# A change to a kernel

A Trainium2 kernel in raw Bass. Each change is traced through the code before it is run; then its result is given, and at the end why.

## The inputs

From the reference program:

~~~python
kernel_name = 'mk_adj_resnorm_d2_adj_r2_90fb25'
~~~

The reference program's inputs, by name, type and shape:

~~~text
x: float32 [64, 128, 128]
adj: float32 [128, 128]
L0_gnn_Wg0: float32 [128, 128]
L0_gnn_bg0: float32 [128]
L0_gnn_Wg1: float32 [128, 128]
L0_gnn_bg1: float32 [128]
L0_gnn_Wih: float32 [4, 512, 128]
L0_gnn_Whh: float32 [4, 512, 128]
L0_gnn_bih: float32 [4, 512]
L0_gnn_bhh: float32 [4, 512]
L1_gnn_W: float32 [128, 384]
~~~

## The kernel

This version passes the check below. Parts that the changes do not touch are left out, as marked.

~~~python
from contextlib import ExitStack
import concourse.bass as bass
from concourse import mybir
ALU = mybir.AluOpType
ACT = mybir.ActivationFunctionType
AX_X = mybir.AxisListType.X
F32 = mybir.dt.float32
F32R = mybir.dt.float32r
BF16 = mybir.dt.bfloat16
BATCH, STEPS, DIM = 64, 128, 128
P = 128
GB = 4
GROUPS = BATCH // GB
HEADS = 4
HEAD_DIM = DIM // HEADS
MAX_SKIP = 4
EPS = 1e-5
MASKED = -1e30
# ... lines 19 to 26 stand in the diff
    return (GATE_I, GATE_G, GATE_O) if step == 0 else (GATE_I, GATE_G, GATE_F, GATE_O)
class Jobs:
    def __init__(self, p, jobs_before, gates_before, later_before):
        self.p, self.jobs0, self.gates0, self.later0 = p, jobs_before, gates_before, later_before
# ... lines 31 to 33 left out
    def job(self, pair, step, side):
        return pair * self.jobs_per_pair + (self.jobs0 + 2 * step + side)
    def gates(self, pair, step, side):
        own = 3 * side if step == 0 else 6 + 8 * (step - 1) + 4 * side
        return pair * self.gates_per_pair + (self.gates0 + own)
    def later(self, pair, step, side):
        return pair * self.later_per_pair + (self.later0 + 2 * (step - 1) + side)
    def after(self):
        return (self.job(PAIRS[self.p], 0, 0), self.gates(PAIRS[self.p], 0, 0),
# ... lines 43 to 49 stand in the diff
def gates_before_last(p, step, side):
    if side == 1:
        return len(gates_of(step))
    return len(gates_of(step - 1 if step > 0 else p - 1))
def reach(engine, semaphore, count):
    if not isinstance(count, int) or count > 0:
        engine.wait_ge(semaphore, count)
def build(nc, x, adj, Wg0, bg0, Wg1, bg1, Wih, Whh, bih, bhh, Wqkv, out):
    x_groups = x.rearrange("(g b) t d -> g t b d", b=GB)
    out_groups = out.rearrange("(g b) t d -> g t b d", b=GB)
    with ExitStack() as ctx:
        def sem(name):
            return ctx.enter_context(nc.semaphore(name))
        def sb(stack, name, shape, dtype=F32):
            return stack.enter_context(nc.sbuf_tensor(name, shape, dtype))
        bank = ctx.enter_context(nc.psum_tensor("bank", [P, 8, 512], F32))
        ident = sb(ctx, "ident", [P, P])
# ... lines 67 to 69 left out
        xr = [sb(ctx, f"xr{q}", [P, GB, DIM]) for q in range(2)]
        state = sb(ctx, "state", [P, STEPS, BATCH])
        lstm_mem = ExitStack()
        state_hi = sb(lstm_mem, "state_hi", [P, STEPS, BATCH], F32R)
        state_lo = sb(lstm_mem, "state_lo", [P, STEPS, BATCH], F32R)
        wih_hi = sb(lstm_mem, "wih_hi", [P, MAX_SKIP, 4, P], F32R)
        wih_lo = sb(lstm_mem, "wih_lo", [P, MAX_SKIP, 4, P], F32R)
        whh_hi = sb(lstm_mem, "whh_hi", [P, MAX_SKIP, 4, P], F32R)
        whh_lo = sb(lstm_mem, "whh_lo", [P, MAX_SKIP, 4, P], F32R)
        gate_bias = sb(lstm_mem, "gate_bias", [P, 4 * MAX_SKIP])
        gcn_mem = ExitStack()
        adj_nat = sb(gcn_mem, "adj_nat", [P, P])
        adjT = sb(gcn_mem, "adjT", [P, P])
        wg0 = sb(gcn_mem, "wg0", [P, DIM])
        wg1 = sb(gcn_mem, "wg1", [P, DIM])
        bg0_rows = sb(gcn_mem, "bg0_rows", [P, DIM])
        bg1_rows = sb(gcn_mem, "bg1_rows", [P, DIM])
        bias0 = sb(gcn_mem, "bias0", [P, 1, DIM])
        bias1 = sb(gcn_mem, "bias1", [P, 1, P])
        wih_raw = sb(gcn_mem, "wih_raw", [P, MAX_SKIP, 4, P])
        whh_raw = sb(gcn_mem, "whh_raw", [P, MAX_SKIP, 4, P])
        b_raw = sb(gcn_mem, "b_raw", [4 * MAX_SKIP, 2, P])
        b_sum = sb(gcn_mem, "b_sum", [4 * MAX_SKIP, P])
        ax = [sb(gcn_mem, f"ax{q}", [P, GB * STEPS]) for q in range(2)]
# ... lines 94 to 100 stand in the diff
        gate = [[sb(step_mem, f"gate{q}{k}", [P, N]) for k in QUARTERS] for q in range(2)]
        in_cell = [sb(step_mem, f"in_cell{q}", [P, N]) for q in range(2)]
        cell = [sb(step_mem, f"cell{q}", [P, N]) for q in range(2)]
# ... lines 104 to 117 left out
        kT = [sb(attn_mem, f"kT{q}", [P, GB, STEPS]) for q in range(2)]
# ... lines 119 to 138 left out
        half_made, var1_done, var2_done = sem("half_made"), sem("var1_done"), sem("var2_done")
        adj_in, gcn_weights_in, lstm_weights_in = sem("adj_in"), sem("gcn_weights_in"), sem("lstm_weights_in")
        qkv_weights_in = sem("qkv_weights_in")
        x_in = [sem(f"x_in{q}") for q in range(2)]
        zeroed, ident_made, ident_bf_made = sem("zeroed"), sem("ident_made"), sem("ident_bf_made")
        prep_pe, prep_act, prep_dve = sem("prep_pe"), sem("prep_act"), sem("prep_dve")
        mask_made = sem("mask_made")
        ax_mm, ax_copied, xw_mm, pre0_done, h0_done = (sem(s) for s in ("ax_mm", "ax_copied", "xw_mm", "pre0_done", "h0_done"))
        ah_mm, ah_copied, hw_mm, pre1_done, hi1_done, lo1_done = (
# ... lines 148 to 153 stand in the diff
            sem(s) for s in ("cell_done", "tanh_done", "hid_done", "hid_hi_done", "job_done"))
        hg_done, hgT_mm, y_done, bn1_done, mv1_done, rstd1_done, x1_done, x1_kept = (
            sem(s) for s in ("hg_done", "hgT_mm", "y_done", "bn1_done", "mv1_done", "rstd1_done", "x1_done", "x1_kept"))
        x1T_mm, x1T_done, q_mm, qT_done, k_mm, kT_done, v_mm, v_done = (
            sem(s) for s in ("x1T_mm", "x1T_done", "q_mm", "qT_done", "k_mm", "kT_done", "v_mm", "v_done"))
        k_zeroed = sem("k_zeroed")
        k_in = [sem(f"k_in{q}") for q in range(2)]
        oT_done, o_mm, rden_done, scaled_done, z_done, bn2_done, mv2_done, rstd2_done, res_done = (
            sem(s) for s in ("oT_done", "o_mm", "rden_done", "scaled_done", "z_done", "bn2_done", "mv2_done", "rstd2_done", "res_done"))
        stored = [sem(f"stored{q}") for q in range(2)]
        s_mm, max_done, exp_done, pT_mm, pT_done, pv_mm = (
            sem(s) for s in ("s_mm", "max_done", "exp_done", "pT_mm", "pT_done", "pv_mm"))
        QUADS = 2 * MAX_SKIP - 1
        quads = [(wih_raw, wih_hi, wih_lo, p) for p in range(MAX_SKIP)] + \
                [(whh_raw, whh_hi, whh_lo, p) for p in range(1, MAX_SKIP)]
        def columns(buffer, p):
            return buffer[:, 0:CHUNK[p] * BATCH].rearrange("k (w b) -> k w b", b=BATCH)
        def window(buffer, p, pair, step, side):
            part = buffer[:, 0:WINDOWS[p] * p, :].rearrange("k (w s) b -> k w s b", s=p)
# ... lines 173 to 197 stand in the diff
            return not isinstance(g, int) or 0 <= g < GROUPS
        block = ctx.enter_context(nc.Block())
        @block.sync
        def _(sp):
            sp.dma_start(adj_nat[:], adj).then_inc(adj_in, 16)
            def load_x(g, q):
                reach(sp, ax_mm, g - 1)
                sp.dma_start(xr[q][:], x_groups[g]).then_inc(x_in[q], 16)
            load_x(0, 0)
            sp.dma_start(wg0[:], Wg0).then_inc(gcn_weights_in, 16)
            sp.dma_start(bg0_rows[:], bg0.partition_broadcast(P)).then_inc(gcn_weights_in, 16)
            sp.dma_start(bg1_rows[:], bg1.partition_broadcast(P)).then_inc(gcn_weights_in, 16)
            sp.dma_start(wg1[:], Wg1).then_inc(gcn_weights_in, 16)
# ... lines 211 to 214 left out
            def piece_loads(g, q):
                if exists(g + 2):
                    if isinstance(g, int) and g < 0:
                        sp.wait_ge(ax_mm, GROUPS)
# ... lines 219 to 234 left out
            def body(g, q):
                piece_loads(g, q)
                piece_keys(g, q)
                piece_store(g, q)
# ... lines 239 to 242 left out
        def _(pool):
# ... lines 244 to 253 left out
            def body(g, q):
                if exists(g + 2):
                    reach(pool, hgT_mm, g + 1)
                    b0 = (g + 2) * GB
                    pool.tensor_copy(hg[q][:], state[:, :, bass.ds(b0, GB)].rearrange("k t b -> k b t")).then_inc(hg_done, 1)
                if exists(g - 2):
                    pool.wait_ge(mv2_done, g - 1)
                    pool.tensor_tensor(var2[q][:], mv2[q][:, :, 1], eps[:], ALU.add).then_inc(var2_done, 1)
                    pool.wait_ge(var2_done, g - 1)
                    pool.tensor_tensor(rstd2[q][:], var2[q][:], minus_half[:], ALU.pow).then_inc(rstd2_done, 1)
                if exists(g + 2):
                    pool.wait_ge(mv1_done, g + 3)
                    reach(pool, x1_done, (g + 1) * GB)
                    pool.tensor_tensor(var1[q][:], mv1[q][:, :, 1], eps[:], ALU.add).then_inc(var1_done, 1)
                    pool.wait_ge(var1_done, g + 3)
                    pool.tensor_tensor(rstd1[q][:], var1[q][:], minus_half[:], ALU.pow).then_inc(rstd1_done, 1)
                    pool.wait_ge(x1_done, (g + 3) * GB)
                    pool.tensor_copy(x1_all[:, bass.ds(b0, GB), :], x1[q][:]).then_inc(x1_kept, 1)
            attention_schedule(pool, body)
        @block.tensor
        def _(pe):
            pe.wait_ge(ident_made, 1)
            pe.wait_ge(adj_in, 16)
            pe.transpose(bank[:, 0, 0:P], adj_nat[:], ident[:]).then_inc(prep_pe, 1)
            pe.wait_ge(prep_act, 1)
            pe.wait_ge(gcn_weights_in, 64)
# ... lines 280 to 352 stand in the diff
                outs = {k: columns(bank[:, side * 4 + k, :], p) for k in gates}
                for k in gates:
                    mm = product(outs[k], p, k, wih_hi, wih_lo, x_hi, x_lo, True, step == 0)
                    if step == 0:
                        mm.then_inc(gate_mm, 1)
                if step > 0:
                    pe.wait_ge(job_done, JOBS[p].job(pair, step, side) - 1)
                    for k in gates:
                        product(outs[k], p, k, whh_hi, whh_lo, columns(hid_hi[side], p), columns(hid_lo[side], p),
                                False, True).then_inc(gate_mm, 1)
            lstm_schedule(pe, before, job)
            def piece_hgT(g, q):
# ... lines 365 to 368 left out
                for b in range(GB):
                    mm = pe.transpose(bank[:, HG_BANK, b * P:(b + 1) * P], hg[q][:, b, :], ident[:])
                mm.then_inc(hgT_mm, 1)
            def piece_x1T(g, q):
# ... lines 373 to 375 left out
                for b in range(GB):
                    mm = pe.transpose(bank[:, HG_BANK, b * P:(b + 1) * P], x1[q][:, b, :], ident[:])
                mm.then_inc(x1T_mm, 1)
            def piece_qk(g, q):
# ... lines 380 to 387 left out
                pe.matmul(bank[:, K_BANK, :], wqkv[:, DIM:2 * DIM], x1T[q][:], start=True, stop=True).then_inc(k_mm, 1)
            def piece_v(g, q):
                if not exists(g):
                    return
                pe.wait_ge(qT_done, g + 1)
                for b in range(GB):
                    mm = pe.matmul(bank[:, Q_BANK, b * P:(b + 1) * P], x1T[q][:, b * P:(b + 1) * P],
                                   wqkv[:, 2 * DIM:3 * DIM], start=True, stop=True)
                mm.then_inc(v_mm, 1)
            def piece_o(g, q):
                if not exists(g):
                    return
                pe.wait_ge(oT_done, g + 1)
                reach(pe, kT_done, g + 2 if not isinstance(g, int) else min(g + 2, GROUPS))
                for b in range(GB):
                    mm = pe.transpose(bank[:, K_BANK, b * P:(b + 1) * P], oT[q][:, b * P:(b + 1) * P], ident[:])
                mm.then_inc(o_mm, 1)
            def scores(g, q, b):
                if not exists(g):
                    return
                n = g * GB + b
                if b == 0:
                    pe.wait_ge(k_in[q], g * 32 + (64 - 32 * q))
                reach(pe, exp_done, n - 1)
                if isinstance(g, int) and g == 0 and b == 0:
                    pe.wait_ge(mask_made, 1)
                    pe.wait_ge(ident_bf_made, 1)
                out_bank = bank[:, S_BANK[b % 2], :].rearrange("i (h j) -> i h j", h=HEADS)
                pe.matmul(out_bank, qT[q][:, b * P:(b + 1) * P], k_diag[q][:, b, :, :], start=True, stop=False)
                pe.matmul(out_bank, ident_bf[:], mask[:].to_broadcast([P, HEADS, P]), start=False, stop=True).then_inc(s_mm, 1)
            def turn_probs(g, b):
                if not exists(g):
                    return
                n = g * GB + b
                pe.wait_ge(exp_done, n + 1)
                reach(pe, pT_done, n - 1)
                for h in range(HEADS):
                    mm = pe.transpose(bank[:, PT_BANK[b % 2], h * P:(h + 1) * P], probs[b % 2][:, h, :], ident[:])
                mm.then_inc(pT_mm, 1)
            def values(g, q, b):
                if not exists(g):
                    return
                n = g * GB + b
                pe.wait_ge(pT_done, n + 1)
                if b == 0:
                    pe.wait_ge(v_done, g + 1)
                    reach(pe, oT_done, g)
                for h in range(HEADS):
                    rows = slice(h * HEAD_DIM, (h + 1) * HEAD_DIM)
                    mm = pe.matmul(bank[rows, O_BANK, b * P:(b + 1) * P], v[q][:, b, rows], probsT[b % 2][:, h, :],
                                   start=True, stop=True)
                mm.then_inc(pv_mm, 1)
# ... lines 440 to 461 stand in the diff
            act.dma_start(wih_raw[:], Wih.rearrange("p (q r) k -> r p q k", r=P)).then_inc(lstm_weights_in, 16)
            act.dma_start(whh_raw[:], Whh.rearrange("p (q r) k -> r p q k", r=P)).then_inc(lstm_weights_in, 16)
            act.dma_start(b_raw[:, 0, :], bih.rearrange("p (q r) -> (p q) r", r=P)).then_inc(lstm_weights_in, 16)
            act.dma_start(b_raw[:, 1, :], bhh.rearrange("p (q r) -> (p q) r", r=P)).then_inc(lstm_weights_in, 16)
            act.dma_start(wqkv[:], Wqkv).then_inc(qkv_weights_in, 16)
            act.wait_ge(prep_pe, 1)
# ... lines 468 to 514 stand in the diff
                    act.wait_ge(gate_mm, before + (n + 1))
                    act.activation(columns(gate[side][k], p), columns(bank[:, side * 4 + k, :], p), GATE_FUNCTION[k],
                                   bias=gate_bias[:, 4 * (p - 1) + k:4 * (p - 1) + k + 1]).then_inc(gate_done, 1)
                act.wait_ge(cell_done, JOBS[p].job(pair, step, side) + 1)
                act.activation(columns(cell_tanh[side], p), columns(cell[side], p), ACT.Tanh).then_inc(tanh_done, 1)
            lstm_schedule(act, lambda p: None, job)
            def copy_x1T(g, q):
# ... lines 522 to 524 left out
                reach(act, v_mm, g - 1)
                act.copy(x1T[q][:], bank[:, HG_BANK, :]).then_inc(x1T_done, 1)
            def copy_qT(g, q):
                if not exists(g):
                    return
# ... lines 530 to 535 stand in the diff
                n = g * GB + b
                act.wait_ge(max_done, n + 1)
                reach(act, pT_mm, n - 1)
                if b == 0:
                    reach(act, rden_done, g - 1)
                for h in range(HEADS):
                    e = act.activation(probs[b % 2][:, h, :], bank[:, S_BANK[b % 2], h * P:(h + 1) * P], ACT.Exp,
                                       bias=neg_max[b % 2][:, h:h + 1], accum_out=den[q][:, b * HEADS + h:b * HEADS + h + 1])
                e.then_inc(exp_done, 1)
            def copy_pT(g, b):
                if not exists(g):
                    return
                n = g * GB + b
                act.wait_ge(pT_mm, n + 1)
                reach(act, pv_mm, n - 1)
                act.copy(probsT[b % 2][:], bank[:, PT_BANK[b % 2], :].rearrange("j (h i) -> j h i", h=HEADS)).then_inc(pT_done, 1)
# ... lines 552 to 566 stand in the diff
            dve.wait_ge(adj_in, 16)
            dve.tensor_scalar(mask[:, 0, :], adj_nat[:], 0.0, MASKED, ALU.is_equal, ALU.mult).then_inc(mask_made, 1)
            dve.wait_ge(prep_pe, 3)
            dve.tensor_copy(bias0[:, 0, :], bank[:, 1, 0:P]).then_inc(prep_dve, 1)
            dve.tensor_copy(bias1[:, 0, :], bank[:, 3, 0:P]).then_inc(prep_dve, 1)
            dve.wait_ge(prep_dve, 2)
# ... lines 573 to 612 stand in the diff
                c = columns(cell[side], p)
                dve.wait_ge(gate_done, g0 + 2)
                if step == 0:
                    dve.tensor_tensor(c, i_, g_, ALU.mult).then_inc(cell_done, 1)
                else:
                    m = JOBS[p].later(pair, step, side)
                    new = columns(in_cell[side], p)
                    dve.tensor_tensor(new, i_, g_, ALU.mult).then_inc(in_cell_done, 1)
                    dve.wait_ge(gate_done, g0 + 3)
                    dve.tensor_tensor(c, f_, c, ALU.mult).then_inc(kept_done, 1)
# ... lines 623 to 625 left out
                if step == p - 1:
                    full, hi, lo = (window(s, p, pair, step, side) for s in (state, state_hi, state_lo))
                else:
                    full, hi, lo = (columns(s[side], p) for s in (hid, hid_hi, hid_lo))
                dve.wait_ge(tanh_done, j + 1)
                dve.tensor_tensor(full, o_, columns(cell_tanh[side], p), ALU.mult).then_inc(hid_done, 1)
                dve.wait_ge(hid_done, j + 1)
                dve.tensor_copy(hi, full).then_inc(hid_hi_done, 1)
# ... lines 634 to 657 left out
            def residual1(g, q):
# ... lines 659 to 661 left out
                dve.wait_ge(x_in[q], g * 8 + (16 - 8 * q) + 16 * (GROUPS // 2))
# ... lines 663 to 667 left out
            def norm1(g, q):
                if not exists(g):
                    return
                dve.wait_ge(rstd1_done, g + 1)
                reach(dve, x1_kept, g - 1)
                reach(dve, x1T_mm, g - 1)
# ... lines 674 to 685 stand in the diff
                dve.wait_ge(v_mm, g + 1)
                reach(dve, pv_mm, (g - 1) * GB)
                dve.tensor_copy(v[q][:], bank[:, Q_BANK, :].rearrange("t (b d) -> t b d", b=GB)).then_inc(v_done, 1)
            def copy_oT(g, q):
# ... lines 690 to 702 stand in the diff
                    return
                dve.wait_ge(o_mm, g + 1)
                dve.wait_ge(rden_done, g + 1)
                dve.tensor_tensor(z[q][:].rearrange("t b (h d) -> t (b h) d", h=HEADS),
                                  bank[:, K_BANK, :].rearrange("t (c d) -> t c d", d=HEAD_DIM),
                                  rden[q][:].to_broadcast([P, GB * HEADS, HEAD_DIM]), ALU.mult).then_inc(scaled_done, 1)
                dve.wait_ge(scaled_done, g + 1)
                dve.wait_ge(x1_kept, g + 1)
                dve.tensor_tensor(z[q][:], z[q][:], x1_all[:, bass.ds(g * GB, GB), :], ALU.add).then_inc(z_done, 1)
                dve.wait_ge(z_done, g + 1)
                partial_stats(z[q], stats2[q], bn2_done)
            def norm2(g, q):
# ... lines 715 to 721 stand in the diff
                last.then_inc(res_done, 1)
            def body(g, q):
                r = (q + 1) % 2
                maximum(g, 0)
                reciprocal(g - 1, r)
                residual2(g - 2, q)
# ... lines 728 to 742 stand in the diff
           "L0_gnn_bih", "L0_gnn_bhh", "L1_gnn_W")
def kernel(**inputs):
# ... lines 745 to 757 left out
~~~

## The check

Each version is built for the chip and then run in the instruction-level simulator with its race detector on. The run must end, and the outputs must be finite and agree with the reference within bounds. A version can fail by a data race, a semaphore race, a deadlock, NaN or inf, wrong values, a read of memory that it has not written, or a refusal by the build. The simulator fills memory that was never written with NaN and refuses most reads of bytes that still belong to an earlier tile. The race detector takes semaphore waits and drains, with what follows from them, as order. Queue order serves between TensorE's matmuls and transposes, except in the row-tile case below; on another engine it does not order a compute instruction's write after an earlier compute instruction's read, whatever the distance. It also counts as data races, when nothing orders them, two engines on one PSUM bank and 32-partition quadrant, reads included; two matmuls from different row tiles of one tiling mode into one bank and quadrant; and two Pool instructions in which different Q7 cores both read or both write the same 16 partitions, the cores being counted from each operand's start partition. A wait on an engine's compute instruction covers its earlier compute instructions. Most reads of SBUF or PSUM bytes last written under another tensor's name are refused, padding included.

## Change 1, to the kernel above

~~~diff
--- before.py
+++ after.py
@@ -19,8 +19,8 @@
 QUARTERS = (0, 1, 2, 3)
 GATE_I, GATE_F, GATE_G, GATE_O = QUARTERS
 GATE_FUNCTION = {GATE_I: ACT.Sigmoid, GATE_F: ACT.Sigmoid, GATE_G: ACT.Tanh, GATE_O: ACT.Sigmoid}
-WINDOWS = {p: STEPS // p for p in range(1, MAX_SKIP + 1)}
-CHUNK = {1: 8, 2: 8, 3: 7, 4: 8}
+WINDOWS = {p: STEPS // p for p in range(2, MAX_SKIP + 1)}
+CHUNK = {2: 8, 3: 7, 4: 8}
 PAIRS = {p: WINDOWS[p] // CHUNK[p] // 2 for p in CHUNK}
 assert all(PAIRS[p] * 2 * CHUNK[p] == WINDOWS[p] for p in CHUNK)
 def gates_of(step):
@@ -43,7 +43,7 @@
                 PAIRS[self.p] * self.later_per_pair + self.later0)
 JOBS = {}
 _counts = (0, 0, 0)
-for _p in range(1, MAX_SKIP + 1):
+for _p in range(2, MAX_SKIP + 1):
     JOBS[_p] = Jobs(_p, *_counts)
     _counts = JOBS[_p].after()
 ALL_JOBS = _counts[0]
@@ -94,7 +94,12 @@
         pre0 = [sb(gcn_mem, f"pre0{q}", [P, GB, DIM]) for q in range(2)]
         h0 = [sb(gcn_mem, f"h0{q}", [P, GB, DIM]) for q in range(2)]
         ah = [sb(gcn_mem, f"ah{q}", [P, GB * STEPS]) for q in range(2)]
-        pre1 = [sb(gcn_mem, f"pre1{q}", [P, GB, STEPS]) for q in range(2)]
+        pre1 = [sb(gcn_mem, f"pre1{q}", [P, GB * STEPS]) for q in range(2)]
+        h1_hi = [sb(gcn_mem, f"h1_hi{q}", [P, GB * STEPS], F32R) for q in range(2)]
+        h1_lo = [sb(gcn_mem, f"h1_lo{q}", [P, GB * STEPS], F32R) for q in range(2)]
+        gate1 = [[sb(gcn_mem, f"gate1{q}{k}", [P, GB * STEPS]) for k in range(3)] for q in range(2)]
+        cell1 = [sb(gcn_mem, f"cell1{q}", [P, GB * STEPS]) for q in range(2)]
+        cell1_tanh = [sb(gcn_mem, f"cell1_tanh{q}", [P, GB * STEPS]) for q in range(2)]
         gcn_mem.close()
         step_mem = ExitStack()
         N = 512
@@ -148,6 +153,8 @@
             sem(s) for s in ("ah_mm", "ah_copied", "hw_mm", "pre1_done", "hi1_done", "lo1_done"))
         wT_mm, w_hi_done, w_lo_done = sem("wT_mm"), sem("w_hi_done"), sem("w_lo_done")
         bias_sum, bias_mm, bias_done = sem("bias_sum"), sem("bias_mm"), sem("bias_done")
+        gate1_mm, gate1_done, cell1_done, tanh1_done, hid1_done, hid1_hi_done, pass1_done = (
+            sem(s) for s in ("gate1_mm", "gate1_done", "cell1_done", "tanh1_done", "hid1_done", "hid1_hi_done", "pass1_done"))
         gate_mm, gate_done = sem("gate_mm"), sem("gate_done")
         in_cell_done, kept_done = sem("in_cell_done"), sem("kept_done")
         cell_done, tanh_done, hid_done, hid_hi_done, job_done = (
@@ -173,25 +180,38 @@
             return part[:, bass.ds(pair * (2 * CHUNK[p]) + side * CHUNK[p], CHUNK[p]), step, :]
         HG_BANK, Q_BANK, K_BANK, O_BANK = 0, 1, 2, 3
         S_BANK, PT_BANK = (4, 5), (6, 7)
+        AX_BANK, XW_BANK, AH_BANK, HW_BANK, GATE1_BANK, W_BANK = 0, 1, 2, 3, (4, 5, 6), 7
+        def graph_schedule(engine, body):
+            for g in range(4):
+                body(g, g % 2)
+            with engine.Fori(0, (GROUPS - 4) // 2) as i:
+                for side in range(2):
+                    body(i * 2 + (4 + side), side)
+            for g in range(GROUPS, GROUPS + 2):
+                body(g, g % 2)
+        def weight_quads(g):
+            if not isinstance(g, int) or g > 3:
+                return ()
+            return ((0,), (1, 2), (3, 4), (5, 6))[g]
         def lstm_schedule(engine, before, job):
-            first = [(0, 0), (0, 1)]
-            for p in range(1, MAX_SKIP + 1):
+            for p in range(2, MAX_SKIP + 1):
                 before(p)
                 start = 0
-                if p == 1:
-                    for step, side in first:
-                        job(p, 0, step, side, True)
+                if p == 2:
+                    for step in range(p):
+                        for side in range(2):
+                            job(p, 0, step, side)
                     start = 1
                 with engine.Fori(start, PAIRS[p]) as pair:
                     for step in range(p):
                         for side in range(2):
-                            job(p, pair, step, side, False)
+                            job(p, pair, step, side)
         def attention_schedule(engine, body):
-            for g in range(-2, 2):
+            for g in range(-2, 4):
                 body(g, g % 2)
-            with engine.Fori(0, (GROUPS - 4) // 2) as i:
+            with engine.Fori(0, (GROUPS - 6) // 2) as i:
                 for side in range(2):
-                    body(i * 2 + (2 + side), side)
+                    body(i * 2 + (4 + side), side)
             for g in range(GROUPS - 2, GROUPS + 2):
                 body(g, g % 2)
         def exists(g):
@@ -280,73 +300,81 @@
             pe.matmul(bank[:, 1, 0:P], adjT[:], bg0_rows[:], start=True, stop=True).then_inc(prep_pe, 1)
             pe.matmul(bank[:, 3, 0:P], bg1_rows[:], adjT[:], start=True, stop=True).then_inc(prep_pe, 1)
             pe.wait_ge(prep_dve, 2)
-            def first(g, q):
-                pe.wait_ge(x_in[q], g * 8 + (16 - 8 * q))
-                reach(pe, ax_copied, g - 1)
-                for b in range(GB):
-                    mm = pe.matmul(bank[:, q, b * P:(b + 1) * P], xr[q][:, b, :], adjT[:], start=True, stop=True)
-                mm.then_inc(ax_mm, 1)
-            def second_adj(g, q):
-                pe.wait_ge(h0_done, g + 1)
-                reach(pe, ah_copied, g - 1)
-                for b in range(GB):
-                    mm = pe.matmul(bank[:, 4 + q, b * P:(b + 1) * P], h0[q][:, b, :], adjT[:], start=True, stop=True)
-                mm.then_inc(ah_mm, 1)
-            def first_w(g, q):
-                pe.wait_ge(ax_copied, g + 1)
-                reach(pe, pre0_done, g - 1)
-                for b in range(GB):
-                    mm = pe.matmul(bank[:, 2 + q, b * P:(b + 1) * P], ax[q][:, b * P:(b + 1) * P], wg0[:], start=True, stop=True)
-                mm.then_inc(xw_mm, 1)
-            def second_w(g, q):
-                pe.wait_ge(ah_copied, g + 1)
-                reach(pe, pre1_done, g - 1)
-                pe.matmul(bank[:, 6 + q, :], wg1[:], ah[q][:], start=True, stop=True).then_inc(hw_mm, 1)
-            first(0, 0)
-            first_w(0, 0)
-            def later_first(g, q):
-                first(g, q)
-            def later_second(g, q):
-                second_adj(g, q)
-                first_w(g + 1, (q + 1) % 2)
-                second_w(g, q)
-            for g in (1, 2):
-                later_first(g, g % 2)
-                later_second(g - 1, (g - 1) % 2)
-            with pe.Fori(0, (GROUPS - 4) // 2) as i:
-                for side in range(2):
-                    later_first(i * 2 + (3 + side), (3 + side) % 2)
-                    later_second(i * 2 + (2 + side), side)
-            later_first(GROUPS - 1, (GROUPS - 1) % 2)
-            later_second(GROUPS - 2, (GROUPS - 2) % 2)
-            second_adj(GROUPS - 1, (GROUPS - 1) % 2)
-            second_w(GROUPS - 1, (GROUPS - 1) % 2)
-            pe.wait_ge(lstm_weights_in, 16 * 4)
-            pe.wait_ge(ax_copied, GROUPS)
-            for n, (raw, _, _, p) in enumerate(quads):
-                reach(pe, w_lo_done, n - 1)
-                for k in QUARTERS:
-                    mm = pe.transpose(bank[:, n % 2, k * P:(k + 1) * P], raw[:, p, k, :], ident[:])
-                mm.then_inc(wT_mm, 1)
-            pe.wait_ge(bias_sum, 1)
-            pe.wait_ge(pre0_done, GROUPS)
-            pe.transpose(bank[:, 2, 0:4 * MAX_SKIP], b_sum[:], ident[0:4 * MAX_SKIP, 0:4 * MAX_SKIP]).then_inc(bias_mm, 1)
-            def before(p):
-                if p == 1:
-                    pe.wait_ge(w_lo_done, QUADS)
-                    pe.wait_ge(w_hi_done, QUADS)
-                    pe.wait_ge(bias_done, 1)
-                    pe.wait_ge(lo1_done, GROUPS)
-                    pe.wait_ge(hi1_done, GROUPS)
-                else:
-                    pe.wait_ge(job_done, JOBS[p].jobs0 - 2)
-                    pe.wait_ge(gate_done, JOBS[p].gates0 - gates_before_last(p - 1, 0, 0))
             def product(out_bank, p, k, hi, lo, x_hi, x_lo, first, last):
                 pe.matmul(out_bank, lo[:, p - 1, k, :], x_hi, start=first, stop=False)
                 pe.matmul(out_bank, hi[:, p - 1, k, :], x_lo, start=False, stop=False)
                 return pe.matmul(out_bank, hi[:, p - 1, k, :], x_hi, start=False, stop=last)
-            def job(p, pair, step, side, early):
-                if not early:
+            def adj_x(g, q):
+                if not exists(g):
+                    return
+                pe.wait_ge(x_in[q], g * 8 + (16 - 8 * q))
+                reach(pe, ax_copied, g)
+                for b in range(GB):
+                    mm = pe.matmul(bank[:, AX_BANK, b * P:(b + 1) * P], xr[q][:, b, :], adjT[:], start=True, stop=True)
+                mm.then_inc(ax_mm, 1)
+            def adj_h(g, q):
+                if not exists(g):
+                    return
+                pe.wait_ge(h0_done, g + 1)
+                reach(pe, ah_copied, g)
+                for b in range(GB):
+                    mm = pe.matmul(bank[:, AH_BANK, b * P:(b + 1) * P], h0[q][:, b, :], adjT[:], start=True, stop=True)
+                mm.then_inc(ah_mm, 1)
+            def times_wg0(g, q):
+                if not exists(g):
+                    return
+                pe.wait_ge(ax_copied, g + 1)
+                reach(pe, pre0_done, g)
+                for b in range(GB):
+                    mm = pe.matmul(bank[:, XW_BANK, b * P:(b + 1) * P], ax[q][:, b * P:(b + 1) * P], wg0[:], start=True, stop=True)
+                mm.then_inc(xw_mm, 1)
+            def times_wg1(g, q):
+                if not exists(g):
+                    return
+                pe.wait_ge(ah_copied, g + 1)
+                reach(pe, pre1_done, g)
+                pe.matmul(bank[:, HW_BANK, :], wg1[:], ah[q][:], start=True, stop=True).then_inc(hw_mm, 1)
+            def pass1_gates(g, q):
+                if not exists(g):
+                    return
+                if isinstance(g, int) and g == 0:
+                    pe.wait_ge(w_lo_done, 1)
+                    pe.wait_ge(bias_done, 1)
+                pe.wait_ge(lo1_done, g + 1)
+                reach(pe, gate1_done, g * 3)
+                for n, k in enumerate(gates_of(0)):
+                    product(bank[:, GATE1_BANK[n], :], 1, k, wih_hi, wih_lo, h1_hi[q][:], h1_lo[q][:], True,
+                            True).then_inc(gate1_mm, 1)
+            def turn_weights(g):
+                for n in weight_quads(g):
+                    raw, p = quads[n][0], quads[n][3]
+                    if n == 0:
+                        pe.wait_ge(lstm_weights_in, 16 * 4)
+                        pe.wait_ge(bias_sum, 1)
+                        pe.transpose(bank[:, W_BANK, 0:4 * MAX_SKIP], b_sum[:],
+                                     ident[0:4 * MAX_SKIP, 0:4 * MAX_SKIP]).then_inc(bias_mm, 1)
+                        pe.wait_ge(bias_done, 1)
+                    reach(pe, w_lo_done, n)
+                    for k in QUARTERS:
+                        mm = pe.transpose(bank[:, W_BANK, k * P:(k + 1) * P], raw[:, p, k, :], ident[:])
+                    mm.then_inc(wT_mm, 1)
+            def graph_body(g, q):
+                r = (q + 1) % 2
+                adj_x(g, q)
+                adj_h(g - 1, r)
+                turn_weights(g)
+                times_wg0(g, q)
+                times_wg1(g - 1, r)
+                pass1_gates(g - 2, q)
+            graph_schedule(pe, graph_body)
+            def before(p):
+                if p == 2:
+                    pe.wait_ge(w_lo_done, QUADS)
+                    pe.wait_ge(pass1_done, GROUPS)
+                else:
+                    pe.wait_ge(job_done, JOBS[p].jobs0 - 2)
+            def job(p, pair, step, side):
+                if not (isinstance(pair, int) and step == 0):
                     pe.wait_ge(gate_done, JOBS[p].gates(pair, step, side) - gates_before_last(p, step, side))
                 x_hi, x_lo = (window(s, p, pair, step, side) for s in (state_hi, state_lo))
                 gates = gates_of(step)
@@ -440,22 +468,22 @@
             def body(g, q):
                 r = (q + 1) % 2
                 scores(g, q, 0)
+                turn_probs(g - 1, 2)
                 piece_x1T(g + 1, r)
+                values(g - 1, r, 1)
+                scores(g, q, 1)
                 turn_probs(g - 1, 3)
-                values(g - 1, r, 2)
-                scores(g, q, 1)
                 piece_hgT(g + 2, q)
                 piece_qk(g + 1, r)
+                values(g - 1, r, 2)
+                scores(g, q, 2)
                 turn_probs(g, 0)
+                piece_v(g + 1, r)
                 values(g - 1, r, 3)
-                scores(g, q, 2)
-                piece_v(g + 1, r)
+                scores(g, q, 3)
                 turn_probs(g, 1)
+                piece_o(g - 1, r)
                 values(g, q, 0)
-                scores(g, q, 3)
-                piece_o(g - 1, r)
-                turn_probs(g, 2)
-                values(g, q, 1)
             attention_schedule(pe, body)
         @block.scalar
         def _(act):
@@ -468,47 +496,65 @@
             act.copy(adjT[:], bank[:, 0, 0:P]).then_inc(prep_act, 1)
             act.wait_ge(ident_made, 1)
             act.copy(ident_bf[:], ident[:]).then_inc(ident_bf_made, 1)
-            def first(g, q):
+            def copy_ax(g, q):
+                if not exists(g):
+                    return
                 act.wait_ge(ax_mm, g + 1)
                 reach(act, xw_mm, g - 1)
-                act.copy(ax[q][:], bank[:, q, :]).then_inc(ax_copied, 1)
+                act.copy(ax[q][:], bank[:, AX_BANK, :]).then_inc(ax_copied, 1)
             def relu0(g, q):
+                if not exists(g):
+                    return
                 act.wait_ge(pre0_done, g + 1)
                 reach(act, ah_mm, g - 1)
                 act.activation(h0[q][:], pre0[q][:], ACT.Relu).then_inc(h0_done, 1)
-            def second_copy(g, q):
+            def copy_ah(g, q):
+                if not exists(g):
+                    return
                 act.wait_ge(ah_mm, g + 1)
                 reach(act, hw_mm, g - 1)
-                act.copy(ah[q][:], bank[:, 4 + q, :]).then_inc(ah_copied, 1)
+                act.copy(ah[q][:], bank[:, AH_BANK, :]).then_inc(ah_copied, 1)
             def relu1(g, q):
+                if not exists(g):
+                    return
                 act.wait_ge(pre1_done, g + 1)
-                act.activation(state_hi[:, :, bass.ds(g * GB, GB)].rearrange("k t b -> k b t"), pre1[q][:],
-                               ACT.Relu).then_inc(hi1_done, 1)
-            first(0, 0)
-            relu0(0, 0)
-            def second(g, q):
-                second_copy(g, q)
-                relu0(g + 1, (q + 1) % 2)
-                relu1(g, q)
-            for g in (1, 2):
-                first(g, g % 2)
-                second(g - 1, (g - 1) % 2)
-            with act.Fori(0, (GROUPS - 4) // 2) as i:
-                for side in range(2):
-                    first(i * 2 + (3 + side), (3 + side) % 2)
-                    second(i * 2 + (2 + side), side)
-            first(GROUPS - 1, (GROUPS - 1) % 2)
-            second(GROUPS - 2, (GROUPS - 2) % 2)
-            second_copy(GROUPS - 1, (GROUPS - 1) % 2)
-            relu1(GROUPS - 1, (GROUPS - 1) % 2)
-            for n, (_, hi, _, p) in enumerate(quads):
-                act.wait_ge(wT_mm, n + 1)
-                act.copy(hi[:, p, :, :], bank[:, n % 2, :].rearrange("k (q r) -> k q r", q=4)).then_inc(w_hi_done, 1)
-            act.wait_ge(bias_mm, 1)
-            act.copy(gate_bias[:], bank[:, 2, 0:4 * MAX_SKIP]).then_inc(bias_done, 1)
-            act.wait_ge(bias_done, 1)
-            def job(p, pair, step, side, early):
-                if not early:
+                reach(act, gate1_mm, (g - 1) * 3)
+                act.activation(h1_hi[q][:], pre1[q][:], ACT.Relu).then_inc(hi1_done, 1)
+            def pass1_gates(g, q):
+                if not exists(g):
+                    return
+                reach(act, hid1_done, g - 1)
+                for n, k in enumerate(gates_of(0)):
+                    act.wait_ge(gate1_mm, g * 3 + (n + 1))
+                    act.activation(gate1[q][n][:], bank[:, GATE1_BANK[n], :], GATE_FUNCTION[k],
+                                   bias=gate_bias[:, k:k + 1]).then_inc(gate1_done, 1)
+            def pass1_tanh(g, q):
+                if not exists(g):
+                    return
+                act.wait_ge(cell1_done, g + 1)
+                act.activation(cell1_tanh[q][:], cell1[q][:], ACT.Tanh).then_inc(tanh1_done, 1)
+            def split_weights(g):
+                for n in weight_quads(g):
+                    hi, p = quads[n][1], quads[n][3]
+                    if n == 0:
+                        act.wait_ge(bias_mm, 1)
+                        act.copy(gate_bias[:], bank[:, W_BANK, 0:4 * MAX_SKIP]).then_inc(bias_done, 1)
+                        act.wait_ge(bias_done, 1)
+                    act.wait_ge(wT_mm, n + 1)
+                    act.copy(hi[:, p, :, :], bank[:, W_BANK, :].rearrange("k (q r) -> k q r", q=4)).then_inc(w_hi_done, 1)
+            def graph_body(g, q):
+                r = (q + 1) % 2
+                pass1_tanh(g - 3, r)
+                copy_ax(g, q)
+                copy_ah(g - 1, r)
+                split_weights(g)
+                relu0(g, q)
+                relu1(g - 1, r)
+                pass1_gates(g - 2, q)
+            graph_schedule(act, graph_body)
+            pass1_tanh(GROUPS - 1, (GROUPS - 1) % 2)
+            def job(p, pair, step, side):
+                if not (isinstance(pair, int) and step == 0):
                     act.wait_ge(job_done, JOBS[p].job(pair, step, side) - 1)
                 before = JOBS[p].gates(pair, step, side)
                 for n, k in enumerate(gates_of(step)):
@@ -530,6 +576,12 @@
                 act.wait_ge(q_mm, g + 1)
                 reach(act, s_mm, (g - 1) * GB)
                 act.mul(qT[q][:], bank[:, Q_BANK, :], HEAD_DIM ** -0.5).then_inc(qT_done, 1)
+            def copy_kT(g, q):
+                if not exists(g):
+                    return
+                act.wait_ge(k_mm, g + 1)
+                reach(act, k_in[q], g * 32 - 32 * q)
+                act.copy(kT[q][:], bank[:, K_BANK, :].rearrange("k (b t) -> k b t", b=GB)).then_inc(kT_done, 1)
             def exponentials(g, q, b):
                 if not exists(g):
                     return
@@ -552,15 +604,16 @@
             def body(g, q):
                 r = (q + 1) % 2
                 exponentials(g, q, 0)
+                copy_pT(g - 1, 2)
                 copy_x1T(g + 1, r)
+                exponentials(g, q, 1)
                 copy_pT(g - 1, 3)
-                exponentials(g, q, 1)
                 copy_qT(g + 1, r)
+                copy_kT(g + 1, r)
+                exponentials(g, q, 2)
                 copy_pT(g, 0)
-                exponentials(g, q, 2)
+                exponentials(g, q, 3)
                 copy_pT(g, 1)
-                exponentials(g, q, 3)
-                copy_pT(g, 2)
             attention_schedule(act, body)
         @block.vector
         def _(dve):
@@ -573,40 +626,72 @@
             dve.wait_ge(lstm_weights_in, 16 * 4)
             dve.tensor_tensor(b_sum[:], b_raw[:, 0, :], b_raw[:, 1, :], ALU.add).then_inc(bias_sum, 1)
             def add0(g, q):
+                if not exists(g):
+                    return
                 dve.wait_ge(xw_mm, g + 1)
                 reach(dve, h0_done, g - 1)
-                dve.tensor_tensor(pre0[q][:], bank[:, 2 + q, :].rearrange("t (b d) -> t b d", b=GB),
+                dve.tensor_tensor(pre0[q][:], bank[:, XW_BANK, :].rearrange("t (b d) -> t b d", b=GB),
                                   bias0[:].to_broadcast([P, GB, DIM]), ALU.add).then_inc(pre0_done, 1)
             def add1(g, q):
+                if not exists(g):
+                    return
                 dve.wait_ge(hw_mm, g + 1)
                 reach(dve, lo1_done, g - 1)
-                dve.tensor_tensor(pre1[q][:], bank[:, 6 + q, :].rearrange("k (b t) -> k b t", b=GB),
+                dve.tensor_tensor(pre1[q][:].rearrange("k (b t) -> k b t", b=GB),
+                                  bank[:, HW_BANK, :].rearrange("k (b t) -> k b t", b=GB),
                                   bias1[:].to_broadcast([P, GB, STEPS]), ALU.add).then_inc(pre1_done, 1)
             def low1(g, q):
+                if not exists(g):
+                    return
                 dve.wait_ge(hi1_done, g + 1)
-                columns_of_group = bass.ds(g * GB, GB)
-                dve.scalar_tensor_tensor(out=state_lo[:, :, columns_of_group].rearrange("k t b -> k b t"), in0=pre1[q][:],
-                                         scalar=0.0,
-                                         in1=state_hi[:, :, columns_of_group].rearrange("k t b -> k b t").bitcast(F32),
+                dve.scalar_tensor_tensor(out=h1_lo[q][:], in0=pre1[q][:], scalar=0.0, in1=h1_hi[q][:].bitcast(F32),
                                          op0=ALU.max, op1=ALU.subtract).then_inc(lo1_done, 1)
-            add0(0, 0)
-            def second(g, q):
-                add0(g + 1, (q + 1) % 2)
-                add1(g, q)
-                low1(g, q)
-            for g in (1, 2):
-                second(g - 1, (g - 1) % 2)
-            with dve.Fori(0, (GROUPS - 4) // 2) as i:
-                for side in range(2):
-                    second(i * 2 + (2 + side), side)
-            second(GROUPS - 2, (GROUPS - 2) % 2)
-            add1(GROUPS - 1, (GROUPS - 1) % 2)
-            low1(GROUPS - 1, (GROUPS - 1) % 2)
-            for n, (_, hi, lo, p) in enumerate(quads):
-                dve.wait_ge(w_hi_done, n + 1)
-                dve.tensor_tensor(lo[:, p, :, :], bank[:, n % 2, :].rearrange("k (q r) -> k q r", q=4),
-                                  hi[:, p, :, :].bitcast(F32), ALU.subtract).then_inc(w_lo_done, 1)
-            def job(p, pair, step, side, early):
+            def pass1_cell(g, q):
+                if not exists(g):
+                    return
+                dve.wait_ge(gate1_done, g * 3 + 2)
+                reach(dve, tanh1_done, g - 1)
+                dve.tensor_tensor(cell1[q][:], gate1[q][0][:], gate1[q][1][:], ALU.mult).then_inc(cell1_done, 1)
+            def group_states(buffer, g):
+                return buffer[:, :, bass.ds(g * GB, GB)].rearrange("k t b -> k b t")
+            def pass1_hidden(g, q):
+                if not exists(g):
+                    return
+                dve.wait_ge(tanh1_done, g + 1)
+                dve.wait_ge(gate1_done, g * 3 + 3)
+                dve.tensor_tensor(group_states(state, g), gate1[q][2][:].rearrange("k (b t) -> k b t", b=GB),
+                                  cell1_tanh[q][:].rearrange("k (b t) -> k b t", b=GB), ALU.mult).then_inc(hid1_done, 1)
+            def pass1_hi(g, q):
+                if not exists(g):
+                    return
+                dve.wait_ge(hid1_done, g + 1)
+                dve.tensor_copy(group_states(state_hi, g), group_states(state, g)).then_inc(hid1_hi_done, 1)
+            def pass1_lo(g, q):
+                if not exists(g):
+                    return
+                dve.wait_ge(hid1_hi_done, g + 1)
+                dve.tensor_tensor(group_states(state_lo, g), group_states(state, g), group_states(state_hi, g).bitcast(F32),
+                                  ALU.subtract).then_inc(pass1_done, 1)
+            def split_weights(g):
+                for n in weight_quads(g):
+                    _, hi, lo, p = quads[n]
+                    dve.wait_ge(w_hi_done, n + 1)
+                    dve.tensor_tensor(lo[:, p, :, :], bank[:, W_BANK, :].rearrange("k (q r) -> k q r", q=4),
+                                      hi[:, p, :, :].bitcast(F32), ALU.subtract).then_inc(w_lo_done, 1)
+            def graph_body(g, q):
+                r = (q + 1) % 2
+                pass1_hidden(g - 3, r)
+                pass1_hi(g - 3, r)
+                split_weights(g)
+                add0(g, q)
+                pass1_lo(g - 3, r)
+                add1(g - 1, r)
+                low1(g - 1, r)
+                pass1_cell(g - 2, q)
+            graph_schedule(dve, graph_body)
+            for piece in (pass1_hidden, pass1_hi, pass1_lo):
+                piece(GROUPS - 1, (GROUPS - 1) % 2)
+            def job(p, pair, step, side):
                 j = JOBS[p].job(pair, step, side)
                 g0 = JOBS[p].gates(pair, step, side)
                 i_, f_, g_, o_ = (columns(gate[side][k], p) for k in QUARTERS)
@@ -674,12 +759,6 @@
                 for b in range(GB):
                     dve.tensor_scalar(x1[q][:, b, :], y[q][:, b, :], mv1[q][:, b, 0:1], rstd1[q][:, b:b + 1],
                                       ALU.subtract, ALU.mult).then_inc(x1_done, 1)
-            def copy_kT(g, q):
-                if not exists(g):
-                    return
-                dve.wait_ge(k_mm, g + 1)
-                reach(dve, k_in[q], (g - 1) * 32 + 32 * (1 - q) if not isinstance(g, int) else 64 * (g // 2))
-                dve.tensor_copy(kT[q][:], bank[:, K_BANK, :].rearrange("k (b t) -> k b t", b=GB)).then_inc(kT_done, 1)
             def copy_v(g, q):
                 if not exists(g):
                     return
@@ -690,13 +769,11 @@
                 if not exists(g):
                     return
                 dve.wait_ge(pv_mm, (g + 1) * GB)
-                reach(dve, o_mm, g - 1)
                 dve.tensor_copy(oT[q][:], bank[:, O_BANK, :]).then_inc(oT_done, 1)
             def reciprocal(g, q):
                 if not exists(g):
                     return
                 dve.wait_ge(exp_done, (g + 1) * GB)
-                reach(dve, scaled_done, g - 1)
                 dve.reciprocal(rden[q][:, :, 0], den[q][:]).then_inc(rden_done, 1)
             def residual2(g, q):
                 if not exists(g):
@@ -715,7 +792,7 @@
                 if not exists(g):
                     return
                 dve.wait_ge(rstd2_done, g + 1)
-                reach(dve, stored[q], (g - 1) * 8 + 8 * (1 - q) if not isinstance(g, int) else 16 * (g // 2))
+                reach(dve, stored[q], g * 8 - 8 * q)
                 for b in range(GB):
                     last = dve.tensor_scalar(res[q][:, b, :], z[q][:, b, :], mv2[q][:, b, 0:1], rstd2[q][:, b:b + 1],
                                              ALU.subtract, ALU.mult)
@@ -728,15 +805,14 @@
                 stats_ready(g - 2, bn2_done)
                 maximum(g, 1)
                 mean_var(g - 2, stats2[q], mv2[q], mv2_done)
-                copy_kT(g + 1, r)
                 residual1(g + 2, q)
                 stats_ready(g + 2, bn1_done)
                 maximum(g, 2)
                 mean_var(g + 2, stats1[q], mv1[q], mv1_done)
                 norm2(g - 2, q)
-                copy_oT(g - 1, r)
                 maximum(g, 3)
                 copy_v(g + 1, r)
+                copy_oT(g - 1, r)
                 norm1(g + 2, q)
             attention_schedule(dve, body)
 _INPUTS = ("x", "adj", "L0_gnn_Wg0", "L0_gnn_bg0", "L0_gnn_Wg1", "L0_gnn_bg1", "L0_gnn_Wih", "L0_gnn_Whh",
~~~

### Trace

1. The hunks, in order.
   - Constants and `JOBS`: pass 1 leaves the job tables, so p runs 2 to 4 and the counters start at p=2.
   - Buffers: `pre1` is reshaped, and `h1_hi`, `h1_lo`, `gate1`, `cell1`, `cell1_tanh` join `gcn_mem`.
   - Semaphores: seven new pass-1 names.
   - Schedules: `graph_schedule` and `weight_quads` are new, `lstm_schedule` is cut, and `attention_schedule` peels -2..3 with a Fori of (16-6)/2=5 trips.
   - PE prologue: single banks 0..3, gates in 4..6, weights in 7.
   - PE attention body: turns and values are issued later relative to scores.
   - ACT: graph pieces, plus `copy_kT` reading K_BANK (2).
   - ACT body: reordered to match.
   - DVE: graph pieces; `copy_kT` removed; `o_mm`, `scaled_done` and `stored` waits dropped or rewritten; `copy_oT` moved after `copy_v`.

2. Space. State, hi and lo take 3 x 32768 = 98304. The four split weights take 32768 and `gate_bias` 64. `xr` takes 4096 and `ident` 512. In `gcn_mem`: eight 512-byte tiles 4096, raw weights 16384, `b_raw` and `b_sum` 1536, `ax` 4096, and `pre0`, `h0`, `ah`, `pre1` 16384. New: 8192 + 12288 + 4096 + 4096 = 28672. The sum is 206912 against about 212992 (208 KiB). The rest, 6080 bytes, must hold the unprinted lines 67-69. The names used elsewhere (`wqkv` 1536, mask and `ident_bf` a few hundred each, small constants) suggest about 2 KiB. No overflow follows from the printed lines.

3. Does the graph pipeline hang? Body 0: PE does adj_x(0), then waits on `bias_sum`. DVE issued that before its graph, and ACT's `split_weights(0)` follows `copy_ax(0)`. `w_lo_done` rises to 1 from DVE body 0, which PE needs for quad 1 in body 1. Quad 2 needs w_lo_done 2, made in DVE body 1 before any wait on later PE work. Group 0 gates are issued in body 2 (lo1_done 1 from DVE body 1). `pass1_cell(0)` ends DVE body 2, `pass1_tanh(0)` opens ACT body 3, and `pass1_hidden(0)` opens DVE body 3. The last group: body 17 runs pass1_gates(15), and the tail runs tanh and hidden. No cycle appears.

4. Are graph banks and buffers protected? adj_x(g) waits `ax_copied` g, times_wg0 waits `pre0_done` g, adj_h waits `ah_copied` g, times_wg1 waits `pre1_done` g, and gates wait `gate1_done` 3g: each is the previous reader of its single bank. In W_BANK, the bias transpose is followed by `pe.wait_ge(bias_done, 1)`; DVE reads after `w_hi_done`, so ACT and DVE do not meet. `h1_hi` reuse waits gate1_mm 3(g-1), the gates of g-2. `cell1` waits tanh1_done g-1, and `gate1` waits hid1_done g-1. These close.

5. The LSTM entry: the first p=2 jobs skip the gate and job waits. PE waits `w_lo_done` 7 and `pass1_done` 16; the latter follows hid1, gate1 and tanh1 of all groups, so the banks and the overlaid `gcn_mem` bytes are finished with. For p=3 the Fori pair is not an int, so the gate wait remains. This closes.

6. Attention order, body g. exp(g,0) wants pT_mm 4g-1, that is turn (g-1,2), issued right after scores(g,0). exp(g,1) wants 4g, turn (g-1,3), issued after scores(g,1). exp(g,2) wants turn (g,0) and exp(g,3) wants turn (g,1); both follow the matching scores. PT bank reuse waits pT_done n-1, and `probsT` reuse waits pv_mm n-1. values(g-1,3) needs copy_pT(g-1,3), which sits before copy_qT on ACT. No cycle is found.

7. Dropped DVE waits. `copy_oT(g-1)` overwrites oT of g-3; in the same body `residual2(g-2)` earlier waited o_mm g-1, which covers transpose g-3. `reciprocal(g-1)` overwrites rden of g-3, whose reader was followed by DVE's own `scaled_done` wait in body g-1. norm2's stored count g*8-8q: group 2 gives 16, group 3 gives 16, consistent with one store per slot. kT's count g*32-32q: group 2 gives 64, which equals what scores(0) awaits. All close.

8. K_BANK after `copy_kT` moved. PE body g issues `piece_qk(g + 1, r)`, which writes bank 2 with K of g+1, and later `piece_o(g - 1, r)`, which transposes into the same bank 2. Between them ACT's `copy_kT(g + 1, r)` must read. What orders that read before the overwrite? `piece_o` called with g' = g-1 has `reach(pe, kT_done, g + 2 ...)`, so it waits for kT_done g+1. copy_kT(g+1) is increment g+2. In body 1: piece_o(0) waits kT_done 2, while bank 2 holds K of group 2, whose copy brings the count to 3. The direct wait is one short.

9. Does another wait cover it? Before the change, DVE did copy_kT(g+1) ahead of copy_oT(g-1), so `oT_done` g covered it. Now the ACT order is exp(g,1), copy_pT(g-1,3), copy_qT(g+1), copy_kT(g+1), exp(g,2), copy_pT(g,0). PE waits between qk and o:
   - values(g-1,2): pT_done 4g-1.
   - scores(g,2): exp_done 4g+1.
   - turn(g,0): exp_done 4g+1, pT_done 4g-1.
   - piece_v: qT_done g+2.
   - values(g-1,3): pT_done 4g.
   - scores(g,3): exp_done 4g+2.
   - turn(g,1): exp_done 4g+2, pT_done 4g.

   The latest ACT instruction among these is copy_qT, just before copy_kT.

10. Through DVE: `oT_done` g follows maximum(g,3), copy_v(g+1) and norm2. copy_v waits v_mm, which is PE. maximum's lines are left out; its two-slot `neg_max` needs only exp(g,1), which precedes copy_kT. Pool waits hgT_mm, mv and x1 counts, none later on ACT. Nothing printed orders copy_kT(g+1) before piece_o(g-1). The Trainium skill's PSUM page says two engines on one bank and quadrant, even a read against a TensorE write, collide rather than stall.

11. Weighing. The graph stage, the LSTM entry, the exp and turn chain and the dropped DVE waits hold. The K_BANK read by ACT against the TensorE transpose is unordered from body 1 on, whatever the timing, and a detector that goes by waits would report it. Only an unseen stronger wait, such as one in `maximum`, could close it. The forecast is a data race on bank 2.

Verdict before the run: it fails with a data race (chance of passing: 13 in 100).

### Result

The version failed with a data race.

~~~text
PsumBankConflict: PSUM bank conflict (core 0): PE WRITE(bank) and the earlier Activation READ(bank) both use PSUM bank 2, partitions 0-31, and nothing orders them: the earlier instruction is Activation instruction #412 and engine PE is only synchronized with Activation instructions through #411.
Prior Instruction I-2760 : ACT TensorCopy wait:S[k_in0]>=64 out=[dt.float32@kT0_set:[[512, 128], [1, 512]]] in=[dt.float32@bank_set+1024:[[4096, 128], [1, 512]]]  update:S[kT_done]++1
Current Instruction I-1484 :  PE Matmult wait:S[kT_done]>=2 out=[dt.float32@bank_set+1024:[[4096, 128], [1, 128]]] in=[dt.float32@ident_set:[[128, 128], [1, 128]], dt.float32@oT0_set:[[512, 128], [1, 128]]] start_tensor_calc=True stop_tensor_calc=True is_transpose=True tile_size=(128, 128) tile_position=(0, 0) 
~~~

## Trying a fix

Step 8 found it. PE's `I-1484`, the transpose into bank 2 from `oT0`, waits `kT_done` >=2; ACT's `I-2760`, #412, reads that bank into `kT0` for group 2 and makes count 3, while PE is synchronized only through #411. `piece_o(g)` needs count `g + 3`.

~~~diff
--- before.py
+++ after.py
@@ -427,5 +427,5 @@
                     return
                 pe.wait_ge(oT_done, g + 1)
-                reach(pe, kT_done, g + 2 if not isinstance(g, int) else min(g + 2, GROUPS))
+                reach(pe, kT_done, g + 3 if not isinstance(g, int) else min(g + 3, GROUPS))
                 for b in range(GB):
                     mm = pe.transpose(bank[:, K_BANK, b * P:(b + 1) * P], oT[q][:, b * P:(b + 1) * P], ident[:])
~~~

For `piece_o(0)` the wait becomes 3, exactly the reading copy; the cap of 16 serves the last groups. No hang follows: `copy_kT(g + 1)` needs `piece_qk(g + 1)`, issued earlier in the same PE body, and keys of an older group, and the ACT work before it needs only earlier PE pieces. In the loop the count stays at most 15. The risk left is a later fault that the first one hid, perhaps in left-out waits. Chance of passing: 85 in 100.

The patched version passed the check.

The run confirms that waiting for the copy's own count closes the fault without a deadlock; the patched version was not run on a chip. The patch cures it: the order added is the one missing, and the change stays whole. In the forecast, "needs only earlier PE pieces" leaves out DVE: `exponentials` also has `act.wait_ge(max_done, n + 1)` and, for `b == 0`, a wait on `rden_done`. The lines of `maximum` and the first lines of `copy_x1T` and `piece_qk` are left out, so that no hang comes through them is shown by the run alone.

## Why change 1 failed

The rule, in the check and on the Trainium skill's PSUM page: two engines on one bank and quadrant must be ordered. The count was already one short in the passing kernel; there `copy_kT` ran on DVE ahead of `copy_oT`, so PE's `oT_done` wait covered it. That page says such a write against a ScalarE read raises an error and that the reader mostly gets wrong data, so a chip is exposed if they overlap; not run.

The trace in hindsight. The forecast was right. Steps 8 and 9 hold and decided it: the count one short, then the lost DVE cover. The message settles step 10's doubt: the left-out lines of `maximum` add no order that covers the read. Step 2's space estimate rested on unprinted buffers; the version was built and simulated, so it fit. The patched version's pass found no fault in the places that steps 3 to 7 closed, in the simulator only.

To carry over. When an access moves to another engine, or behind the instruction whose wait covered it, recount the waits before the next access that conflicts with it: a count that is too low may have been covered by a later instruction on the old engine.
